# Moving the later Strassen weight sums out of the first pair's tail into the second pair's group loop, with staging in the free end of the hidden buffer

A Trainium2 kernel in raw Bass, reviewed for correctness before it was run.

## The reference

~~~python
import numpy as np
import jax
import jax.numpy as jnp
def _softmax(x, axis=-1):
    return jax.nn.softmax(x, axis=axis)
def _gelu(x):
    return jax.nn.gelu(x, approximate=True)
def _silu(x):
    return jax.nn.silu(x)
def _sigmoid(x):
    return jax.nn.sigmoid(x)
def _layernorm(x, axis=-1, eps=1e-05):
    m = jnp.mean(x, axis=axis, keepdims=True)
    v = jnp.var(x, axis=axis, keepdims=True)
    return (x - m) / jnp.sqrt(v + eps)
def _scatter_add(tgt, idx, src, axis=0):
    return tgt.at[idx].add(src)
def _segment_sum(src, seg, n):
    return jax.ops.segment_sum(src, seg, n)
kernel_name = 'mk_recurrent_d1_jaxref_r4_6749d9'
def setup_inputs(seed: int=0):
    np.random.seed(seed)
    _w = jnp.asarray
    def _L0_attn_setup():
        import jax, jax.numpy as jnp
        import numpy as np
        D_MODEL = 512
        N_HEADS = 16
        HEAD_DIM = D_MODEL // N_HEADS
        SCALE = HEAD_DIM ** (-0.5)
        key = jax.random.key(seed)
        ks = jax.random.split(key, 9)
        B, L, D = (4, 1024, D_MODEL)
        s = 1.0 / np.sqrt(D)
        inp = {'x': jax.random.normal(ks[0], (B, L, D), dtype=jnp.float32)}
        inp['Wq'] = jax.random.normal(ks[1], (D, D), dtype=jnp.float32) * s
        inp['bq'] = jnp.zeros((D,), dtype=jnp.float32)
        inp['Wk'] = jax.random.normal(ks[2], (D, D), dtype=jnp.float32) * s
        inp['bk'] = jnp.zeros((D,), dtype=jnp.float32)
        inp['Wv'] = jax.random.normal(ks[3], (D, D), dtype=jnp.float32) * s
        inp['bv'] = jnp.zeros((D,), dtype=jnp.float32)
        inp['Wo'] = jax.random.normal(ks[4], (D, D), dtype=jnp.float32) * s
        inp['bo'] = jnp.zeros((D,), dtype=jnp.float32)
        return inp
    _L0_attn_in = _L0_attn_setup()
    def _L0_ffn_setup():
        import jax, jax.numpy as jnp
        import numpy as np
        HIDDEN = 512
        INTER = 2048
        SCALE = 64.0
        def fwht(x):
            orig_shape = x.shape
            n = orig_shape[-1]
            x = x.reshape(-1, n)
            h = 1
            while h < n:
                x = x.reshape(-1, n // (2 * h), 2, h)
                a, b = (x[:, :, 0, :], x[:, :, 1, :])
                x = jnp.stack([a + b, a - b], axis=2).reshape(-1, n)
                h *= 2
            return (x / jnp.sqrt(jnp.asarray(n, x.dtype))).reshape(orig_shape)
        key = jax.random.key(seed)
        ks = jax.random.split(key, 8)
        inp = jax.random.normal(ks[0], (4, 512, HIDDEN), dtype=jnp.float32)
        SU_ug = jnp.where(jax.random.bernoulli(ks[1], 0.5, (HIDDEN,)), 1.0, -1.0).astype(jnp.float32)
        SU_dp = jnp.where(jax.random.bernoulli(ks[2], 0.5, (INTER,)), 1.0, -1.0).astype(jnp.float32)
        Wscale_ug = jax.random.uniform(ks[3], (2 * INTER,), jnp.float32, 0.5, 1.5)
        Wscale_dp = jax.random.uniform(ks[4], (HIDDEN,), jnp.float32, 0.5, 1.5)
        W_up = jax.random.normal(ks[5], (INTER, HIDDEN), dtype=jnp.float32) * 0.02
        W_gate = jax.random.normal(ks[6], (INTER, HIDDEN), dtype=jnp.float32) * 0.02
        W_down = jax.random.normal(ks[7], (HIDDEN, INTER), dtype=jnp.float32) * 0.02
        return {'input': inp, 'SU_ug': SU_ug, 'SU_dp': SU_dp, 'Wscale_ug': Wscale_ug, 'Wscale_dp': Wscale_dp, 'W_up': W_up, 'W_gate': W_gate, 'W_down': W_down}
    _L0_ffn_in = _L0_ffn_setup()
    _d = {'L0_attn_x': _L0_attn_in['x'], 'L0_attn_Wq': _L0_attn_in['Wq'], 'L0_attn_bq': _L0_attn_in['bq'], 'L0_attn_Wk': _L0_attn_in['Wk'], 'L0_attn_bk': _L0_attn_in['bk'], 'L0_attn_Wv': _L0_attn_in['Wv'], 'L0_attn_bv': _L0_attn_in['bv'], 'L0_attn_Wo': _L0_attn_in['Wo'], 'L0_attn_bo': _L0_attn_in['bo'], 'L0_ffn_SU_ug': _L0_ffn_in['SU_ug'], 'L0_ffn_SU_dp': _L0_ffn_in['SU_dp'], 'L0_ffn_Wscale_ug': _L0_ffn_in['Wscale_ug'], 'L0_ffn_Wscale_dp': _L0_ffn_in['Wscale_dp'], 'L0_ffn_W_up': _L0_ffn_in['W_up'], 'L0_ffn_W_gate': _L0_ffn_in['W_gate'], 'L0_ffn_W_down': _L0_ffn_in['W_down']}
    _x0 = _d['L0_attn_x']
    _d['L0_attn_x'] = jax.random.normal(jax.random.fold_in(jax.random.key(seed), 1), (8, 512, 512), dtype=_x0.dtype)
    del _x0
    return _d
def reference(L0_attn_x, L0_attn_Wq, L0_attn_bq, L0_attn_Wk, L0_attn_bk, L0_attn_Wv, L0_attn_bv, L0_attn_Wo, L0_attn_bo, L0_ffn_SU_ug, L0_ffn_SU_dp, L0_ffn_Wscale_ug, L0_ffn_Wscale_dp, L0_ffn_W_up, L0_ffn_W_gate, L0_ffn_W_down):
    def _L0_attn_ref(x, Wq, bq, Wk, bk, Wv, bv, Wo, bo):
        import jax, jax.numpy as jnp
        import numpy as np
        D_MODEL = 512
        N_HEADS = 16
        HEAD_DIM = D_MODEL // N_HEADS
        SCALE = HEAD_DIM ** (-0.5)
        B, L, D = x.shape
        H, Hd = (N_HEADS, HEAD_DIM)
        q = jnp.einsum('bld,ed->ble', x, Wq) + bq
        k = jnp.einsum('bld,ed->ble', x, Wk) + bk
        v = jnp.einsum('bld,ed->ble', x, Wv) + bv
        phi_q = jax.nn.elu(q) + 1.0
        phi_k = jax.nn.elu(k) + 1.0
        phi_q = phi_q.reshape(B, L, H, Hd)
        phi_k = phi_k.reshape(B, L, H, Hd)
        v = v.reshape(B, L, H, Hd)
        kv_sum = jnp.cumsum(phi_k * v, axis=1)
        context = (phi_q * kv_sum).reshape(B, L, D) * SCALE
        return jnp.einsum('bld,ed->ble', context, Wo) + bo
    def _L0_ffn_ref(input, SU_ug, SU_dp, Wscale_ug, Wscale_dp, W_up, W_gate, W_down):
        import jax, jax.numpy as jnp
        import numpy as np
        HIDDEN = 512
        INTER = 2048
        SCALE = 64.0
        def fwht(x):
            orig_shape = x.shape
            n = orig_shape[-1]
            x = x.reshape(-1, n)
            h = 1
            while h < n:
                x = x.reshape(-1, n // (2 * h), 2, h)
                a, b = (x[:, :, 0, :], x[:, :, 1, :])
                x = jnp.stack([a + b, a - b], axis=2).reshape(-1, n)
                h *= 2
            return (x / jnp.sqrt(jnp.asarray(n, x.dtype))).reshape(orig_shape)
        n = SU_ug.shape[0]
        x = input.reshape(-1, n)
        x = fwht(x * SU_ug) / SCALE
        x_up = x @ W_up.T * (Wscale_ug[:INTER] * SCALE)
        x_gate = x @ W_gate.T * (Wscale_ug[INTER:] * SCALE)
        x = jax.nn.silu(x_gate) * x_up
        x = fwht(x * SU_dp) / SCALE
        x = x @ W_down.T * (Wscale_dp * SCALE)
        return x.reshape(input.shape)
    x = L0_attn_x
    xn = _layernorm(x, axis=-1)
    s = _L0_attn_ref(xn, L0_attn_Wq, L0_attn_bq, L0_attn_Wk, L0_attn_bk, L0_attn_Wv, L0_attn_bv, L0_attn_Wo, L0_attn_bo)
    g = _silu(_L0_ffn_ref(xn, L0_ffn_SU_ug, L0_ffn_SU_dp, L0_ffn_Wscale_ug, L0_ffn_Wscale_dp, L0_ffn_W_up, L0_ffn_W_gate, L0_ffn_W_down))
    x = x + s * g
    return x
_drawn_inputs = setup_inputs
def setup_inputs(seed=0):
    import zlib
    import numpy as np
    out = dict(_drawn_inputs(seed))
    spreads = {'L0_attn_bq': (0.0, 0.305),
     'L0_attn_bk': (0.0, 0.281),
     'L0_attn_bv': (0.0, 0.1),
     'L0_attn_bo': (0.0, 0.8)}
    factors = {}
    for name, (base, spread) in spreads.items():
        noise = np.random.default_rng([zlib.crc32(name.encode()), seed]).standard_normal(out[name].shape)
        drawn = base * np.exp(spread * noise) if base else spread * noise
        out[name] = jnp.asarray(drawn.astype(out[name].dtype))
    for name, factor in factors.items():
        out[name] = (out[name] * factor).astype(out[name].dtype)
    return out
~~~

## The kernel before

This version passed the check below.

Parts that the change does not touch are left out, as marked.

~~~python
from contextlib import ExitStack
import concourse.bass as bass
from concourse import mybir
F32 = mybir.dt.float32
F16 = mybir.dt.float16
BF16 = mybir.dt.bfloat16
I32 = mybir.dt.int32
ALU = mybir.AluOpType
ACT = mybir.ActivationFunctionType
AX_X = mybir.AxisListType.X
REDUCE_MAX = bass.bass_isa.ReduceOp.max
P = 128
CHUNKS, T, D = 8, 512, 512
F = 2048
HEAD_DIM = D // 16
KB = D // P
TB = T // P
NI = F // P
EPS = 1e-5
PAIRS = CHUNKS // 2
FP = NI // 2
QKV_GROUPS = 6
GROUPS = QKV_GROUPS + 2 * FP
LOADS = GROUPS + 2 * (KB + 1)
RING = (1, 2, 3, 4, 0)
X_SCALE = 256.0
TOP, TOP_SUM = 14, 12
TINY, TINY_ROOT = 27, 77
TINY_SQUARE = 2.0 ** -100
EXPONENT = 0x7F800000
ROOT_BITS = 127 << 22
INVERSE_ROOT_BITS, NEWTON_STEPS = 0x5F3759DF, 3
MARGIN = 1.02
BK, BV, BQ, SU_UG, SU_DP, WS_GATE, WS_UP = 0, 4, 8, 12, 16, 32, 48
VECS = 64
K, V, Q, O = range(4)
IS_GATE, IS_UP = 3, 4
GATE, UP = 0, 1
HI, LO = 0, 1
B11, B21, B22, T1, T2, T3, T4 = range(7)
B12 = T1
PLAIN_B = ((B11, B12), (B21, B22))
S1, S2, S3, S4, A11, A12, A22 = range(7)
P1, P6, P7, P4, P5, P3, P2 = range(7)
FACTORS = ((A11, B11), (S2, T2), (S3, T3), (A22, T4), (S1, T1), (S4, B22), (A12, B21))
CHAIN_BANKS, LEFT_BANKS, RIGHT_BANKS = (0, 1), (2, 3), (4, 5)
FIRST_BLOCKS = ((0, B11), (0, B21), (1, B11), (1, B21), (0, B12), (0, B22), (1, B12), (1, B22))
FIRST_CHUNKS = (0, 1)
FIRST_TOKENS = {B11: 0, B21: 1, B12: 2, B22: 3}
ROW_OF, CHUNK_OF = (0, 1, 1, 0), (0, 1, 0, 1)
TILE_OF = tuple(2 * r + c for r, c in zip(ROW_OF, CHUNK_OF))
C11, C22, C21, C12 = range(4)
PLAIN_BANKS = (0, 1, 2, 3)
FOLD_BANK, DOWN_FOLD_BANK, NORM_BANK = (4, 5), (6, 7), 7
D_BANK = (7, 0, 1, 2)
R_BANK = (3, 4, 5, 6)
QUADS = (0, 2, 1, 3)
DOWN_FROM, DOWN_EVERY = 20, 16
SCALE_DOWN_AT, FOLD_DOWN_AT, TAKE_DOWN_AT = 4, (7, 9, 11, 13), (9, 11, 13, 14)
DOWN_HIGH_AT, DOWN_LOW_AT = 14, 15
S_TILES = (2, 6, 10) + tuple(4 * g + 1 for g in range(6, GROUPS))
S_EARLY = len(S_TILES)
S_OWN = 3
EARLY_STORES = (3, 5)
def kind_of(g):
    return g % 3 if g < QKV_GROUPS else IS_GATE + (g - QKV_GROUPS) % 2
ON_ACT = (K, Q, IS_GATE)
def tiles_before(p, g):
    return 4 * (p * sum(kind_of(j) in ON_ACT for j in range(GROUPS)) + sum(kind_of(j) in ON_ACT for j in range(g)))
def nth(p, g):
    return GROUPS * (p - 1) + g
def group_order(g):
    if g == 0:
        return [(0, P1), (0, P2), (0, P6), (0, P5), (0, P7), (1, P1)]
    head = [(g - 1, P4), (g, P6), (g - 1, P3), (g, P2), (g, P7)]
# ... lines 76 to 78 left out
ORDER = [at for g in range(GROUPS) for at in group_order(g)]
# ... lines 80 to 88 left out
def build(nc, x, wk_t, wv_t, wq_t, wo_t, ug_t, down_t, vecs, rows, ident_in, hada_in, out):
    scr_g = nc.dram_tensor("scr_g", (GROUPS, P, 4096), F16, kind="Internal").ap()
    scr_f = nc.dram_tensor("scr_f", (2 * FP, P, 1024), F32, kind="Internal").ap()
    scr_d = nc.dram_tensor("scr_d", (KB, P, KB, 1024), F16, kind="Internal").ap()
    scr_o = nc.dram_tensor("scr_o", (P, 4096), F16, kind="Internal").ap()
    with ExitStack() as ctx_stack:
        def sb(name, shape, dt=F32):
            return ctx_stack.enter_context(nc.sbuf_tensor(name, shape, dt))
        def sem(name):
            return ctx_stack.enter_context(nc.semaphore(name))
        h_all = sb("h_all", [P, FP * 2048])
        raw_ug = h_all[:, :].rearrange("p (i m k n) -> p i m k n", i=FP, m=2, k=KB)
        h = h_all[:, :].bitcast(F16).rearrange("p (i t s n) -> p i t s n", i=FP, t=4, s=2)
        ring = sb("ring", [P, 5, 4096], F16)
        xops = sb("xops", [P, 2, 2, 7, 512], F16)
        work = sb("work", [P, 14, 512])
        x_ln, t_sums, b12 = work[:, 0:8, :], work[:, 8:12, :], work[:, 12, :]
        ctx = sb("ctx", [P, 9, 512])
        x_res = sb("x_res", [P, TB, 512])
        gate_g = sb("gate_g", [P, 2, 512])
        s_f = sb("s_f", [P, 2, 512])
        row = sb("row", [P, 2, D])
        bo_row, ws_row = row[:, 0, :], row[:, 1, :]
        ident, hada = sb("ident", [P, P]), sb("hada", [P, P])
        vec = sb("vec", [P, VECS])
        raw_attn = [ctx[:, 0:4, :], ctx[:, 5:9, :], x_res[:, :, :]]
        raw_o = x_res[:, :, :]
        fly = x_res[:, :, :].rearrange("p a n -> p (a n)").rearrange("p (m k n) -> p m k n", m=2, k=KB)
# ... lines 117 to 124 left out
        M_SU, M_GATE, M_UP, M_COEF, M_DOWN = 4, 5, 6, 7, 8
# ... lines 126 to 128 left out
        pw = sb("pw", [P, NI])
        s_attn, i_attn = sb("s_attn", [P, 4]), sb("i_attn", [P, 4])
        bv_in = sb("bv_in", [P, KB])
        s_ug, i_ug = sb("s_ug", [P, 2]), sb("i_ug", [P, 2])
# ... lines 133 to 146 left out
        bank = [ctx_stack.enter_context(nc.psum_tensor(f"bank{i}", [P, 512], F32)) for i in range(8)]
# ... lines 148 to 170 left out
        attn_hi, ug_hi, piece_made = sem("attn_hi"), sem("ug_hi"), sem("piece_made")
        s_summed, s_hi, s_made = sem("s_summed"), sem("s_hi"), sem("s_made")
        d_squared, d_bounded, d_flown = sem("d_squared"), sem("d_bounded"), sem("d_flown")
        d_folded, d_scaled, d_hi, d_made = sem("d_folded"), sem("d_scaled"), sem("d_hi"), sem("d_made")
# ... lines 175 to 180 left out
        copied, summed = sem("copied"), sem("summed")
        act_tiles, phi_made, kv_made, scanned = sem("act_tiles"), sem("phi_made"), sem("kv_made"), sem("scanned")
        ctx_made = sem("ctx_made")
        ctx_max_ready, ctx_max_all_ready, ctx_split = sem("ctx_max_ready"), sem("ctx_max_all_ready"), sem("ctx_split")
        h_made, h_hi, h_ready = sem("h_made"), sem("h_hi"), sem("h_ready")
        quad_done, o_done = sem("quad_done"), sem("o_done")
        z_ready, gate_ready, o_read, out_ready = sem("z_ready"), sem("gate_ready"), sem("o_read"), sem("out_ready")
        block = ctx_stack.enter_context(nc.Block())
        def half_slot(n):
            return ring[:, n // 2, 2048 * (n % 2):2048 * (n % 2) + 2048]
        def first_piece(n):
            return half_slot(n % 3).rearrange("p (s k r n) -> p s k r n", s=2, k=KB, r=2)
        s_raw = half_slot(3).bitcast(F32).rearrange("p (k r n) -> p k r n", k=KB, r=2)
        s_sum = half_slot(4).bitcast(F32).rearrange("p (o k n) -> p o k n", o=4, k=2)
        s_out = half_slot(5).rearrange("p (s m) -> p s m", s=2)
        def weight_of(slot, s, b, kk):
            if b < A11:
                return ring[:, slot, 2048:4096].rearrange("p (s o k n) -> p s o k n", s=2, o=4, k=2)[:, s, b, kk, :]
            plain = ring[:, slot, 0:2048].rearrange("p (s k r n) -> p s k r n", s=2, k=KB, r=2)
            return plain[:, s, kk + (0 if b == A11 else 2), 1 if b == A22 else 0, :]
        def quad(slot):
            return ring[:, slot, :].rearrange("p (e k s n) -> p e k s n", e=KB, k=KB, s=2)
        def o_weight(slot):
            return ring[:, slot, :].rearrange("p (k s n) -> p k s n", k=KB, s=2)
        def raw_down(e):
            return ring[:, 3 + e % 2, :].bitcast(F32).rearrange("p (k n) -> p k n", k=NI)
        def free_tokens(b0, b1, dt):
# ... lines 208 to 214 left out
        def ctx_s(n):
            return ctx[:, n, :].bitcast(F16).rearrange("p (s n) -> p s n", s=2)
        def tokens(c):
            return x[c, :, :].rearrange("(t p) d -> p t d", p=P)
        def attn_rows(w, fp):
            return w.rearrange("p k (r f n) -> p f k r n", r=2, f=2)[:, fp, :, :, :]
        def tile(g, j):
# ... lines 222 to 264 left out
        def _(sp):
# ... lines 266 to 270 left out
            def store_piece(n):
                sp.wait_ge(piece_made, n + 1)
                sp.dma_start(scr_g[n, :, 0:2048], half_slot(n % 3)).then_inc(piece_stored[n % 3], 16)
            def load_down(e):
                if e == 1:
# ... lines 276 to 283 left out
            def load_first_quad(n):
# ... lines 285 to 287 left out
                elif n >= 2:
                    sp.wait_ge(quad_done, n - 1)
                src = scr_d[QUADS[n % KB], :, :, :].rearrange("p e n -> p (e n)")
                sp.dma_start(ring[:, 3 + n % 2, :], src).then_inc(slot_loaded[3 + n % 2], 16)
            def wait_used(p, n):
# ... lines 293 to 295 left out
                elif q < KB:
                    sp.wait_ge(quad_done, KB * (2 * p + cc) + q + 1)
                else:
                    sp.wait_ge(o_done, TB * (2 * p + cc + 1))
            def load(p, n):
                slot, q = slot_of(p, n), (n - GROUPS) % (KB + 1)
                if p > 1 or n >= len(RING):
                    before = LOADS * (p - 1) + n - len(RING)
                    wait_used(1 + before // LOADS, before % LOADS)
                elif slot in (3, 4):
                    sp.wait_ge(quad_done, 7 + slot - 3)
                elif slot == 0:
                    sp.wait_ge(o_done, 2 * TB)
                    sp.wait_ge(o_stored, 16)
                else:
                    sp.wait_ge(s_stored, 16 * GROUPS)
                    for s in range(3):
                        sp.wait_ge(piece_stored[s], 16 * len(range(s, GROUPS, 3)))
                if n < GROUPS:
                    src = scr_g[n, :, :]
                elif q < KB:
                    src = scr_d[QUADS[q], :, :, :].rearrange("p e n -> p (e n)")
                else:
                    src = scr_o
                sp.dma_start(ring[:, slot, :], src).then_inc(slot_loaded[slot], 16)
            def load_x(p):
                sp.wait_ge(h_ready, 32 * p)
                for c in range(2):
                    sp.dma_start(x_ln[:, TB * c:TB * c + TB, :], tokens(2 * p + c)).then_inc(x_ln_loaded[c], 16)
            def load_res(c):
                for t in range(TB):
# ... lines 327 to 341 left out
            for m, w in ((K, wk_t), (V, wv_t), (Q, wq_t)):
                sp.dma_start(raw_attn[m], w).then_inc(attn_raw_loaded[m], 16)
                if m == K:
                    sp.dma_start(vec[:, :], vecs).then_inc(vec_loaded, 16)
# ... lines 346 to 353 left out
            for n in range(GROUPS):
# ... lines 355 to 364 left out
                if n == GROUPS - 3:
                    sp.wait_ge(flown, FP)
                    sp.dma_start(raw_o, wo_t).then_inc(attn_raw_loaded[O], 16)
            load_first_quad(0)
# ... lines 369 to 380 left out
            for p in range(1, PAIRS):
                for n in range(LOADS):
                    load(p, n)
                    if n == len(RING) - 1:
                        store(2 * p - 1)
                        load_res(2 * p)
                    if n == GROUPS + 4 and p < PAIRS - 1:
                        load_x(p + 1)
                store(2 * p)
# ... lines 390 to 394 left out
        def _(pool):
            pool.memset(minus_half[:, :], -0.5).then_inc(halves_set, 1)
            pool.wait_ge(halves_set, 1)
            def rstd_of(p):
                pool.wait_ge(var_ready, p)
                pool.tensor_tensor(rstd[:, :], var_eps[:, :], minus_half[:, :], ALU.pow).then_inc(rstd_ready, 1)
            def all_max(a, b):
                return pool.partition_all_reduce(amax_all[:, a:b], amax[:, a:b], P, REDUCE_MAX)
            def ctx_max_of(p):
                pool.wait_ge(ctx_max_ready, p + 1)
                pool.partition_all_reduce(ctx_max_all[:, :], ctx_max[:, 8:9], P, REDUCE_MAX) \
                    .then_inc(ctx_max_all_ready, 1)
            def down_bound(e):
                pool.wait_ge(d_squared, e + 1)
                all_max(M_DOWN + e, M_DOWN + e + 1).then_inc(d_bounded, 1)
            def load_blocks(n):
                if n < S_OWN:
                    return
                if n > S_OWN:
                    pool.wait_ge(s_summed, n)
                if n < QKV_GROUPS:
                    m, fp = n % 3, n // 3
                    w = attn_rows((wk_t, wv_t, wq_t)[m], fp)
                    for k in range(KB):
                        pool.dma_start(s_raw[:, k, :, :], w[:, k, :, :]).then_inc(s_loaded, 16)
                else:
                    for q in (2 * (n - QKV_GROUPS), 2 * (n - QKV_GROUPS) + 1):
                        pool.wait_ge(stage_stored[q % 4], 16 * (q // 4 + 1))
                    pool.dma_start(s_raw.rearrange("p k r n -> p (k r n)"), scr_f[n - QKV_GROUPS, :, :]) \
                        .then_inc(s_loaded, 16)
            def store_sums(n):
                pool.wait_ge(s_made, n + 1)
                pool.dma_start(scr_g[n, :, 2048:4096], half_slot(5)).then_inc(s_stored, 16)
            for m in (K, V, Q):
                pool.wait_ge(attn_squared, m + 1)
                all_max(m, m + 1).then_inc(attn_bounded, 1)
            load_blocks(0)
            for n in range(GROUPS):
                if n + 1 < GROUPS:
                    load_blocks(n + 1)
                store_sums(n)
                if n == 2:
                    pool.wait_ge(max_ready, 1)
                    all_max(M_SU, M_UP + 1).then_inc(max_all_ready, 1)
                    pool.wait_ge(max_ready, 2)
                    all_max(M_COEF, M_COEF + 1).then_inc(max_all_ready, 1)
                    down_bound(0)
                elif n in (5, 9, 13):
                    down_bound((n - 1) // 4)
                if n == S_EARLY - 1:
                    pool.wait_ge(o_max_ready, 1)
                    all_max(O, O + 1).then_inc(o_bounded, 1)
                    ctx_max_of(0)
                if n == S_EARLY + 1:
                    rstd_of(1)
            for p in range(1, PAIRS):
                if p > 1:
                    rstd_of(p)
                ctx_max_of(p)
        @block.scalar
        def _(act):
            def square_attn(m):
                act.wait_ge(attn_raw_loaded[m], 16)
                if m:
                    act.wait_ge(attn_squared, m)
                act.activation(attn_unkept(), raw_attn[m].rearrange("p a n -> p (a n)"), ACT.Square,
                               accum_out=amax[:, m:m + 1]).then_inc(attn_squared, 1)
            def first_x_high(a):
                kk, b = FIRST_BLOCKS[a]
                act.wait_ge(xp_done, 4 if a < 4 else 8)
                src = bank[(R_BANK if kk else D_BANK)[FIRST_TOKENS[b]]]
                act.activation(xops[:, kk, HI, b, :], src[:, :], ACT.Copy).then_inc(x_hi, 1)
            def x_high(p, kk):
                n = 2 * p + kk
# ... lines 469 to 475 left out
                else:
                    act.wait_ge(t_made, 4 * (n - 2))
                act.activation(b12, bank[R_BANK[2]][:, :], ACT.Copy).then_inc(b12_copied, 1)
                for b, r in ((B11, 0), (B21, 1), (B22, 3)):
                    act.activation(xops[:, kk, HI, b, :], bank[R_BANK[r]][:, :], ACT.Copy).then_inc(x_hi, 1)
            def t_high(p, kk):
                n = 2 * p + kk
                act.wait_ge(t_made, 4 * (n - 2) + 4)
                act.activation(xops[:, kk, HI, T1:T4 + 1, :], t_sums, ACT.Copy).then_inc(x_hi, 1)
            def wait_half_slot(n):
                if n >= 3:
                    act.wait_ge(plain_done, 4 * n - 8)
                    act.wait_ge(piece_stored[n % 3], 16 * (n // 3))
            def attn_high(n):
# ... lines 490 to 492 left out
                act.activation(first_piece(n)[:, HI, :, :, :], attn_rows(raw_attn[m], n // 3), ACT.Copy,
                               scale=s_attn[:, m:m + 1]).then_inc(attn_hi, 1)
            def square(i):
                act.wait_ge(ug_loaded[i], 16)
# ... lines 497 to 500 left out
            def ug_high(n, second):
                q, k0 = 2 * (n - QKV_GROUPS) + second, 0 if second else 2
                act.wait_ge(fold_done, q + 1)
                if q < 4:
                    act.wait_ge(normed, FP)
                else:
                    act.wait_ge(stage_stored[q % 4], 16 * (q // 4))
# ... lines 508 to 510 left out
                for k in range(2):
                    at, m = slice(256 * k, 256 * k + 256), (n - QKV_GROUPS) % 2
                    last = act.activation(stage(q)[:, at], bank[FOLD_BANK[q % 2]][:, at], ACT.Copy,
                                          scale=su_out[:, m, k0 + k:k0 + k + 1])
                last.then_inc(stage_made, 1)
                wait_half_slot(n)
                act.wait_ge(stage_made, q + 1)
                act.activation(first_piece(n)[:, HI, k0:k0 + 2, :, :].rearrange("p k r n -> p (k r n)"), stage(q),
                               ACT.Copy).then_inc(ug_hi, 1)
            def s_high(n):
                act.wait_ge(s_summed, n + 1)
                if n:
                    act.wait_ge(s_stored, 16 * n)
                src = s_sum.rearrange("p o k n -> p (o k n)")
                if n < QKV_GROUPS:
                    last = act.activation(s_out[:, HI, :], src, ACT.Copy, scale=s_attn[:, n % 3:n % 3 + 1])
                else:
                    last = act.activation(s_out[:, HI, :], src, ACT.Copy)
                last.then_inc(s_hi, 1)
            def square_down(e):
                act.wait_ge(d_loaded[e], 16)
                if e:
                    act.wait_ge(d_squared, e)
                act.activation(down_squares, raw_down(e).rearrange("p (r k) n -> p r (k n)", r=KB), ACT.Square,
                               accum_out=amax[:, M_DOWN + e:M_DOWN + e + 1]).then_inc(d_squared, 1)
            def down_high(e):
                for a in range(2):
                    act.wait_ge(d_scaled, 4 * e + 2 * a + 2)
                    if not a:
                        act.wait_ge(d_folded, 4 * e + 4)
                    act.activation(made_down(e)[:, 8 * a:8 * a + 8, HI, :].rearrange("p (r k) n -> p r k n", r=2),
                                   fly_down[:, 2 * a:2 * a + 2, :, :], ACT.Copy).then_inc(d_hi, 1)
            def o_high():
                act.wait_ge(o_scaled, 1)
                act.wait_ge(plain_done, 4 * GROUPS)
                act.wait_ge(piece_stored[0], 16 * 8)
                act.wait_ge(piece_stored[1], 16 * 7)
                act.activation(o_weight(0)[:, :, HI, :], raw_o, ACT.Copy, scale=s_attn[:, O:O + 1]).then_inc(o_hi, 1)
            def copy_sum(p, g, n):
                j = (C11, C12, C22)[n]
                act.wait_ge(product_done, products_to(p, g, (P1, P6, P7)[n]))
                wait_free(act, p, g, j)
                act.activation(tile(g, j), chain_bank(g)[:, :], ACT.Copy).then_inc(copied, 1)
            def take_k_or_q(p, g, j):
                m, fp = g % 3, g // 3
# ... lines 556 to 566 left out
            def take_gate(p, g, j):
# ... lines 568 to 571 left out
                if p == 0 or j == C21:
                    wait_free(act, p, g, j)
                act.activation(tile(g, j), src, ACT.Silu, scale=gate_out[:, at:at + 1]).then_inc(act_tiles, 1)
            def hidden_high(p, g, j):
                i = (g - QKV_GROUPS) // 2
                act.wait_ge(h_made, 32 * p + 4 * i + j + 1)
                if p:
                    act.wait_ge(quad_done, 2 * KB * p)
                act.activation(h[:, i, TILE_OF[j], HI, :], tile(g, j), ACT.Copy).then_inc(h_hi, 1)
            def take(p, g, j):
                kind = kind_of(g)
# ... lines 583 to 632 left out
            for a in range(8):
                first_x_high(a)
            square_attn(V)
            square_attn(Q)
            attn_high(1)
            square(0)
            square(1)
            act.wait_ge(vec_loaded, 16)
            for g in range(GROUPS):
                first_group(g)
            late_high(4 * GROUPS - 2)
            late_high(4 * GROUPS - 1)
            s_high(S_EARLY)
            o_high()
            s_high(S_EARLY + 1)
            silu_outs(0)
            x_high(1, 0)
            t_high(1, 0)
            s_high(S_EARLY + 2)
            x_high(1, 1)
            t_high(1, 1)
            silu_outs(1)
            for p in range(1, PAIRS):
                for g in range(GROUPS):
                    group(p, g)
                for j in (C22, C21, C12):
                    take(p, GROUPS - 1, j)
                if p < PAIRS - 1:
                    x_high(p + 1, 0)
                    t_high(p + 1, 0)
                silu_outs(2 * p)
                if p < PAIRS - 1:
                    x_high(p + 1, 1)
                    t_high(p + 1, 1)
                silu_outs(2 * p + 1)
        @block.vector
        def _(dve):
            class Chain:
# ... lines 671 to 676 left out
            prep = Chain(prep_step)
            def pow2(src, factor, scale, inverse, top=TOP, least=TINY):
                t = pw[:, 0:src.free_size()]
                prep.after(dve.tensor_scalar(t, src, factor, None, ALU.mult))
                prep.after(dve.tensor_scalar(t.bitcast(I32), t.bitcast(I32), EXPONENT, None, ALU.bitwise_and))
                prep.after(dve.tensor_scalar(inverse.bitcast(I32), t.bitcast(I32), float(least << 23),
                                             -float(top << 23), ALU.max, ALU.add))
                prep.after(dve.tensor_scalar(scale.bitcast(I32), inverse.bitcast(I32), -1.0,
                                             float(254 << 23), ALU.mult, ALU.add))
            def root_scale(src, scale, inverse, top, least):
                t = pw[:, 0:src.free_size()]
                prep.after(dve.tensor_scalar(t, src, MARGIN * MARGIN, None, ALU.mult))
# ... lines 689 to 726 left out
            def normalise(t):
                dve.tensor_scalar(x_ln[:, t, :], x_ln[:, t, :], mean_var[:, t, 0:1], rstd[:, t:t + 1],
                                  ALU.subtract, ALU.mult).then_inc(xn_ready, 1)
            def normalise_pair(p):
                dve.wait_ge(rstd_ready, p)
# ... lines 732 to 741 left out
            def x_sums(p, kk):
# ... lines 743 to 747 left out
                if kk:
                    dve.wait_ge(x_ready, n)
                dve.tensor_tensor(t_sums[:, 0, :], b12, r[0], ALU.subtract).then_inc(t_made, 1)
                dve.tensor_tensor(xops[:, kk, LO, B11, :], r[0], xops[:, kk, HI, B11, :], ALU.subtract)
                dve.wait_ge(x_hi, 4 * n + 3)
                dve.tensor_tensor(t_sums[:, 2, :], r[3], b12, ALU.subtract).then_inc(t_made, 1)
                dve.wait_ge(t_made, m + 1)
                dve.tensor_tensor(t_sums[:, 1, :], r[3], t_sums[:, 0, :], ALU.subtract).then_inc(t_made, 1)
                dve.tensor_tensor(xops[:, kk, LO, B21, :], r[1], xops[:, kk, HI, B21, :], ALU.subtract)
                dve.wait_ge(t_made, m + 3)
                dve.tensor_tensor(t_sums[:, 3, :], r[1], t_sums[:, 1, :], ALU.subtract).then_inc(t_made, 1)
                dve.tensor_tensor(xops[:, kk, LO, B22, :], r[3], xops[:, kk, HI, B22, :], ALU.subtract) \
                    .then_inc(x_read, 1)
            def t_low(p, kk):
# ... lines 762 to 768 left out
                last.then_inc(x_ready, 1)
            def add(p, g, j):
                at, m = ((right_bank(g), P2), (left_bank(g), P5), None, (left_bank(g), P3))[j]
                dve.wait_ge(product_done, products_to(p, g, m))
                dve.wait_ge(copied, 3 * nth(p, g) + (1, 3, 0, 2)[j])
                dve.tensor_tensor(tile(g, j), at[:, :], tile(g, j), ALU.add).then_inc(summed, 1)
            def feature(p, g, j):
                n = 16 * p + 8 * (g // 3) + (4 if g % 3 == Q else 0) + j
# ... lines 777 to 808 left out
            def hidden_low(p, g, j):
# ... lines 810 to 813 left out
                dve.wait_ge(h_hi, 32 * p + 4 * i + j + 1)
                dve.tensor_tensor(at[:, LO, :], tile(g, j), at[:, HI, :], ALU.subtract).then_inc(h_ready, 1)
            def use(p, g, j):
                kind = kind_of(g)
# ... lines 818 to 836 left out
            def split_ctx(p, n):
                at = ctx_s(n)
                if n:
                    dve.wait_ge(ctx_split, 8 * p + n)
                prep.after(dve.tensor_scalar(at[:, HI, :], ctx_f(n), s_c[:, 0:1], None, ALU.mult))
                dve.scalar_tensor_tensor(at[:, LO, :], ctx_f(n), s_c[:, 0:1], at[:, HI, :],
                                         ALU.mult, ALU.subtract).then_inc(ctx_split, 1)
            def weight_scale(m):
                dve.wait_ge(attn_bounded, m + 1)
                root_scale(amax_all[:, m:m + 1], s_attn[:, m:m + 1], i_attn[:, m:m + 1], TOP_SUM, TINY_ROOT)
                prep.after(dve.tensor_scalar(i_attn[:, m:m + 1], i_attn[:, m:m + 1], 1.0 / X_SCALE, None, ALU.mult))
                if m == V:
                    dve.wait_ge(vec_loaded, 16)
                    prep.after(dve.tensor_scalar(bv_in[:, :], vec[:, BV:BV + KB], s_attn[:, V:V + 1], X_SCALE,
                                                 ALU.mult, ALU.mult))
                dve.sem_inc(attn_scaled, 1)
            def attn_low(n):
                m = n % 3
                at = first_piece(n)
                dve.wait_ge(attn_hi, n + 1)
                dve.scalar_tensor_tensor(at[:, LO, :, :, :], attn_rows(raw_attn[m], n // 3), s_attn[:, m:m + 1],
                                         at[:, HI, :, :, :], ALU.mult, ALU.subtract).then_inc(piece_made, 1)
            def ug_low(n, second):
                q, k0 = 2 * (n - QKV_GROUPS) + second, 0 if second else 2
                at = first_piece(n)[:, :, k0:k0 + 2, :, :].rearrange("p s k r n -> p s (k r n)")
                dve.wait_ge(ug_hi, q + 1)
                last = dve.tensor_tensor(at[:, LO, :], stage(q), at[:, HI, :], ALU.subtract)
                if second:
                    last.then_inc(piece_made, 1)
            def s_sums(n):
                src = attn_rows(raw_attn[n], 0) if n < S_OWN else s_raw
                a11, a12, a21, a22 = (src[:, k:k + 2, r, :] for r in range(2) for k in (0, 2))
                if n < S_OWN:
                    dve.wait_ge(attn_raw_loaded[n], 16)
                elif n < QKV_GROUPS:
                    dve.wait_ge(s_loaded, 64 * (n - S_OWN + 1))
                else:
                    dve.wait_ge(s_loaded, 64 * (QKV_GROUPS - S_OWN) + 16 * (n - QKV_GROUPS + 1))
                if n:
                    dve.wait_ge(s_made, n)
                prep.after(dve.tensor_tensor(s_sum[:, S1, :, :], a21, a22, ALU.add))
                dve.tensor_tensor(s_sum[:, S3, :, :], a11, a21, ALU.subtract)
                prep.after(dve.tensor_tensor(s_sum[:, S2, :, :], s_sum[:, S1, :, :], a11, ALU.subtract))
                dve.tensor_tensor(s_sum[:, S4, :, :], a12, s_sum[:, S2, :, :], ALU.subtract).then_inc(s_summed, 1)
            def s_low(n):
                src = s_sum.rearrange("p o k n -> p (o k n)")
                dve.wait_ge(s_hi, n + 1)
                if n < QKV_GROUPS:
                    m = n % 3
                    last = dve.scalar_tensor_tensor(s_out[:, LO, :], src, s_attn[:, m:m + 1], s_out[:, HI, :],
                                                    ALU.mult, ALU.subtract)
                else:
                    last = dve.tensor_tensor(s_out[:, LO, :], src, s_out[:, HI, :], ALU.subtract)
                last.then_inc(s_made, 1)
            def read_norms():
                dve.wait_ge(normed, FP)
                dve.tensor_scalar(norms[:, :], bank[NORM_BANK][:, 0:2 * NI], MARGIN, TINY_SQUARE,
                                  ALU.mult, ALU.max).then_inc(norms_read, 1)
                dve.wait_ge(norms_read, 1)
                root(norms[:, :])
                dve.wait_ge(vec_loaded, 16)
                prep.after(absmax(amax[:, M_SU:M_SU + 1], vec[:, SU_UG:SU_UG + KB]))
                dve.tensor_reduce(amax[:, M_GATE:M_UP + 1], norms[:, :].rearrange("p (m i) -> p m i", m=2),
                                  AX_X, ALU.max).then_inc(max_ready, 1)
            def scale_gate_up():
# ... lines 902 to 1002 left out
            def o_low():
                at = o_weight(0)
                dve.wait_ge(o_hi, 1)
                dve.scalar_tensor_tensor(at[:, :, LO, :], raw_o, s_attn[:, O:O + 1], at[:, :, HI, :],
                                         ALU.mult, ALU.subtract).then_inc(o_made, 1)
            def gate_argument(c, t):
                dve.wait_ge(quad_done, KB * c + KB)
                dve.tensor_tensor(gate_g[:, t % 2, :], bank[D_BANK[t]][:, :], ws_row, ALU.mult).then_inc(z_ready, 1)
            def out_scale():
                prep.after(dve.tensor_scalar(o_out[:, :], i_c[:, :], o_in[:, 0:1], None, ALU.mult))
            def gated(c, t):
# ... lines 1014 to 1016 left out
                dve.scalar_tensor_tensor(s_f[:, t % 2, :], bank[R_BANK[t]][:, :], o_out[:, 0:1], bo_row,
                                         ALU.mult, ALU.add).then_inc(o_read, 1)
                dve.wait_ge(o_read, 4 * c + t + 1)
                dve.wait_ge(gate_ready, 4 * c + t + 1)
                prep.after(dve.tensor_tensor(s_f[:, t % 2, :], s_f[:, t % 2, :], gate_g[:, t % 2, :], ALU.mult))
            def residual(c, t):
                dve.wait_ge(x_res_loaded[t], 16 * (c + 1))
                dve.tensor_tensor(x_res[:, t, :], x_res[:, t, :], s_f[:, t % 2, :], ALU.add).then_inc(out_ready, 1)
            def outputs(c):
                if c == 0:
                    for s in range(4):
                        dve.wait_ge(stage_stored[s], 16 * FP)
                gate_argument(c, 0)
                gate_argument(c, 1)
# ... lines 1031 to 1096 left out
            def last_sums(p):
# ... lines 1098 to 1101 left out
                hidden_low(p, g, C22)
                add(p, g, C12)
                use(p, g, C12)
                hidden_low(p, g, C21)
# ... lines 1106 to 1115 left out
            attn_low(0)
            for a in range(8):
                first_x_low(a)
            weight_scale(V)
            attn_low(1)
            weight_scale(Q)
            for g in range(GROUPS):
                first_group(g)
            o_absmax()
            for j in range(4):
                hidden_low(0, GROUPS - 1, j)
            ctx_absmax(0)
            s_sums(S_EARLY)
            o_scale()
            ctx_scale(0)
            s_low(S_EARLY)
            for n in range(4):
                split_ctx(0, n)
            o_low()
            s_sums(S_EARLY + 1)
            for n in range(4, 8):
                split_ctx(0, n)
            s_low(S_EARLY + 1)
            out_scale()
            ln_stats(1)
            normalise_pair(1)
            outputs(0)
            s_sums(S_EARLY + 2)
            x_sums(1, 0)
            t_low(1, 0)
            s_low(S_EARLY + 2)
            x_sums(1, 1)
            t_low(1, 1)
            outputs(1)
            for p in range(1, PAIRS):
                for g in range(GROUPS):
                    group(p, g)
                last_sums(p)
                ctx_absmax(p)
                if p < PAIRS - 1:
                    ln_stats(p + 1)
                    normalise_pair(p + 1)
                ctx_scale(p)
                for n in range(8):
                    split_ctx(p, n)
                if p < PAIRS - 1:
                    x_sums(p + 1, 0)
                    t_low(p + 1, 0)
                out_scale()
                outputs(2 * p)
# ... lines 1166 to 1170 left out
        def _(pe):
            def plain_tile(g, j):
                at, r, c = first_piece(g), ROW_OF[j], CHUNK_OF[j]
                terms = [(kk, dh, s, xs) for kk in range(2) for dh in range(2) for s, xs in ((HI, HI), (HI, LO), (LO, HI))]
                for n, (kk, dh, s, xs) in enumerate(terms):
                    mm = pe.matmul(plain_bank(g, j)[:, :], at[:, s, 2 * dh + kk, r, :],
# ... lines 1177 to 1330 left out
            def down_part(c, a, ts):
# ... lines 1332 to 1353 left out
                if ts[-1] == TB - 1:
                    mm.then_inc(quad_done, 1)
            def down_quad(c, a):
                for ts in ((0, 1), (2, 3)) if a == 0 else ((0, 1, 2, 3),):
                    down_part(c, a, ts)
            def out_product(c, t):
# ... lines 1360 to 1362 left out
                if t == 0:
# ... lines 1364 to 1368 left out
                    if p == 0 and cc == 0:
                        wait_taken(pe, 0, GROUPS - 1, PLAIN_BANKS.index(R_BANK[0]))
                        pe.wait_ge(stage_made, 4 * FP)
                    elif p == 0:
                        pe.wait_ge(x_ready, 4)
# ... lines 1374 to 1411 left out
def kernel(**inputs):
# ... lines 1413 to 1442 left out
    args = [nc.dram_tensor(k, v.shape, mybir.dt.from_np(v.dtype), kind="ExternalInput").ap()
            for k, v in arrays.items()]
    args.append(nc.dram_tensor("out", (CHUNKS, T, D), F32, kind="ExternalOutput").ap())
# ... lines 1446 to 1449 left out
~~~

## The change

The change shortens the first pair by computing only 14 of the 22 groups' weight sums (S1 to S4, split high and low) early, instead of 19. The remaining eight are made during pair 1, one per group from group 2 on. They are staged in the last two blocks of `h_all`, which are idle between pair 0's down products and pair 1's late hidden tiles. Each pair 1 load of a late group waits for its own sum to be stored, and the Pool bounds move to match the new tile schedule.

~~~diff
--- before.py
+++ after.py
@@ -57,10 +57,11 @@
 QUADS = (0, 2, 1, 3)
 DOWN_FROM, DOWN_EVERY = 20, 16
 SCALE_DOWN_AT, FOLD_DOWN_AT, TAKE_DOWN_AT = 4, (7, 9, 11, 13), (9, 11, 13, 14)
 DOWN_HIGH_AT, DOWN_LOW_AT = 14, 15
-S_TILES = (2, 6, 10) + tuple(4 * g + 1 for g in range(6, GROUPS))
+S_TILES = (2, 6, 10) + tuple(4 * g + 1 for g in range(8, 19))
 S_EARLY = len(S_TILES)
+S_LATE_FROM = 2
 S_OWN = 3
 EARLY_STORES = (3, 5)
 def kind_of(g):
     return g % 3 if g < QKV_GROUPS else IS_GATE + (g - QKV_GROUPS) % 2
@@ -97,8 +98,9 @@
         def sem(name):
             return ctx_stack.enter_context(nc.semaphore(name))
         h_all = sb("h_all", [P, FP * 2048])
         raw_ug = h_all[:, :].rearrange("p (i m k n) -> p i m k n", i=FP, m=2, k=KB)
+        h_late = h_all[:, 2048 * (FP - 2):].bitcast(F16)
         h = h_all[:, :].bitcast(F16).rearrange("p (i t s n) -> p i t s n", i=FP, t=4, s=2)
         ring = sb("ring", [P, 5, 4096], F16)
         xops = sb("xops", [P, 2, 2, 7, 512], F16)
         work = sb("work", [P, 14, 512])
@@ -189,11 +191,16 @@
         def half_slot(n):
             return ring[:, n // 2, 2048 * (n % 2):2048 * (n % 2) + 2048]
         def first_piece(n):
             return half_slot(n % 3).rearrange("p (s k r n) -> p s k r n", s=2, k=KB, r=2)
-        s_raw = half_slot(3).bitcast(F32).rearrange("p (k r n) -> p k r n", k=KB, r=2)
-        s_sum = half_slot(4).bitcast(F32).rearrange("p (o k n) -> p o k n", o=4, k=2)
-        s_out = half_slot(5).rearrange("p (s m) -> p s m", s=2)
+        def sum_part(n, a):
+            return half_slot(3 + a) if n < S_EARLY else h_late[:, 2048 * a:2048 * a + 2048]
+        def s_raw(n):
+            return sum_part(n, 0).bitcast(F32).rearrange("p (k r n) -> p k r n", k=KB, r=2)
+        def s_sum(n):
+            return sum_part(n, 1).bitcast(F32).rearrange("p (o k n) -> p o k n", o=4, k=2)
+        def s_out(n):
+            return sum_part(n, 2).rearrange("p (s m) -> p s m", s=2)
         def weight_of(slot, s, b, kk):
             if b < A11:
                 return ring[:, slot, 2048:4096].rearrange("p (s o k n) -> p s o k n", s=2, o=4, k=2)[:, s, b, kk, :]
             plain = ring[:, slot, 0:2048].rearrange("p (s k r n) -> p s k r n", s=2, k=KB, r=2)
@@ -307,11 +314,13 @@
                 elif slot == 0:
                     sp.wait_ge(o_done, 2 * TB)
                     sp.wait_ge(o_stored, 16)
                 else:
-                    sp.wait_ge(s_stored, 16 * GROUPS)
+                    sp.wait_ge(s_stored, 16 * S_EARLY)
                     for s in range(3):
                         sp.wait_ge(piece_stored[s], 16 * len(range(s, GROUPS, 3)))
+                if p == 1 and S_EARLY <= n < GROUPS:
+                    sp.wait_ge(s_stored, 16 * (n + 1))
                 if n < GROUPS:
                     src = scr_g[n, :, :]
                 elif q < KB:
                     src = scr_d[QUADS[q], :, :, :].rearrange("p e n -> p (e n)")
@@ -409,45 +418,47 @@
                 all_max(M_DOWN + e, M_DOWN + e + 1).then_inc(d_bounded, 1)
             def load_blocks(n):
                 if n < S_OWN:
                     return
-                if n > S_OWN:
+                if n == S_EARLY:
+                    pool.wait_ge(quad_done, 2 * KB)
+                elif n > S_OWN:
                     pool.wait_ge(s_summed, n)
                 if n < QKV_GROUPS:
                     m, fp = n % 3, n // 3
                     w = attn_rows((wk_t, wv_t, wq_t)[m], fp)
                     for k in range(KB):
-                        pool.dma_start(s_raw[:, k, :, :], w[:, k, :, :]).then_inc(s_loaded, 16)
+                        pool.dma_start(s_raw(n)[:, k, :, :], w[:, k, :, :]).then_inc(s_loaded, 16)
                 else:
                     for q in (2 * (n - QKV_GROUPS), 2 * (n - QKV_GROUPS) + 1):
                         pool.wait_ge(stage_stored[q % 4], 16 * (q // 4 + 1))
-                    pool.dma_start(s_raw.rearrange("p k r n -> p (k r n)"), scr_f[n - QKV_GROUPS, :, :]) \
+                    pool.dma_start(s_raw(n).rearrange("p k r n -> p (k r n)"), scr_f[n - QKV_GROUPS, :, :]) \
                         .then_inc(s_loaded, 16)
             def store_sums(n):
                 pool.wait_ge(s_made, n + 1)
-                pool.dma_start(scr_g[n, :, 2048:4096], half_slot(5)).then_inc(s_stored, 16)
+                pool.dma_start(scr_g[n, :, 2048:4096], sum_part(n, 2)).then_inc(s_stored, 16)
             for m in (K, V, Q):
                 pool.wait_ge(attn_squared, m + 1)
                 all_max(m, m + 1).then_inc(attn_bounded, 1)
             load_blocks(0)
             for n in range(GROUPS):
-                if n + 1 < GROUPS:
+                if n + 1 < GROUPS and n + 1 != S_EARLY:
                     load_blocks(n + 1)
                 store_sums(n)
                 if n == 2:
                     pool.wait_ge(max_ready, 1)
                     all_max(M_SU, M_UP + 1).then_inc(max_all_ready, 1)
                     pool.wait_ge(max_ready, 2)
                     all_max(M_COEF, M_COEF + 1).then_inc(max_all_ready, 1)
                     down_bound(0)
-                elif n in (5, 9, 13):
-                    down_bound((n - 1) // 4)
+                elif n in (3, 7, 11):
+                    down_bound((n + 1) // 4)
                 if n == S_EARLY - 1:
                     pool.wait_ge(o_max_ready, 1)
                     all_max(O, O + 1).then_inc(o_bounded, 1)
                     ctx_max_of(0)
-                if n == S_EARLY + 1:
                     rstd_of(1)
+                    load_blocks(S_EARLY)
             for p in range(1, PAIRS):
                 if p > 1:
                     rstd_of(p)
                 ctx_max_of(p)
@@ -520,13 +531,13 @@
             def s_high(n):
                 act.wait_ge(s_summed, n + 1)
                 if n:
                     act.wait_ge(s_stored, 16 * n)
-                src = s_sum.rearrange("p o k n -> p (o k n)")
+                src = s_sum(n).rearrange("p o k n -> p (o k n)")
                 if n < QKV_GROUPS:
-                    last = act.activation(s_out[:, HI, :], src, ACT.Copy, scale=s_attn[:, n % 3:n % 3 + 1])
-                else:
-                    last = act.activation(s_out[:, HI, :], src, ACT.Copy)
+                    last = act.activation(s_out(n)[:, HI, :], src, ACT.Copy, scale=s_attn[:, n % 3:n % 3 + 1])
+                else:
+                    last = act.activation(s_out(n)[:, HI, :], src, ACT.Copy)
                 last.then_inc(s_hi, 1)
             def square_down(e):
                 act.wait_ge(d_loaded[e], 16)
                 if e:
@@ -641,21 +652,20 @@
             for g in range(GROUPS):
                 first_group(g)
             late_high(4 * GROUPS - 2)
             late_high(4 * GROUPS - 1)
-            s_high(S_EARLY)
             o_high()
-            s_high(S_EARLY + 1)
             silu_outs(0)
             x_high(1, 0)
             t_high(1, 0)
-            s_high(S_EARLY + 2)
             x_high(1, 1)
             t_high(1, 1)
             silu_outs(1)
             for p in range(1, PAIRS):
                 for g in range(GROUPS):
                     group(p, g)
+                    if p == 1 and S_EARLY <= S_EARLY + g - S_LATE_FROM < GROUPS:
+                        s_high(S_EARLY + g - S_LATE_FROM)
                 for j in (C22, C21, C12):
                     take(p, GROUPS - 1, j)
                 if p < PAIRS - 1:
                     x_high(p + 1, 0)
@@ -863,9 +873,10 @@
                 last = dve.tensor_tensor(at[:, LO, :], stage(q), at[:, HI, :], ALU.subtract)
                 if second:
                     last.then_inc(piece_made, 1)
             def s_sums(n):
-                src = attn_rows(raw_attn[n], 0) if n < S_OWN else s_raw
+                src = attn_rows(raw_attn[n], 0) if n < S_OWN else s_raw(n)
+                to = s_sum(n)
                 a11, a12, a21, a22 = (src[:, k:k + 2, r, :] for r in range(2) for k in (0, 2))
                 if n < S_OWN:
                     dve.wait_ge(attn_raw_loaded[n], 16)
                 elif n < QKV_GROUPS:
@@ -873,21 +884,21 @@
                 else:
                     dve.wait_ge(s_loaded, 64 * (QKV_GROUPS - S_OWN) + 16 * (n - QKV_GROUPS + 1))
                 if n:
                     dve.wait_ge(s_made, n)
-                prep.after(dve.tensor_tensor(s_sum[:, S1, :, :], a21, a22, ALU.add))
-                dve.tensor_tensor(s_sum[:, S3, :, :], a11, a21, ALU.subtract)
-                prep.after(dve.tensor_tensor(s_sum[:, S2, :, :], s_sum[:, S1, :, :], a11, ALU.subtract))
-                dve.tensor_tensor(s_sum[:, S4, :, :], a12, s_sum[:, S2, :, :], ALU.subtract).then_inc(s_summed, 1)
+                prep.after(dve.tensor_tensor(to[:, S1, :, :], a21, a22, ALU.add))
+                dve.tensor_tensor(to[:, S3, :, :], a11, a21, ALU.subtract)
+                prep.after(dve.tensor_tensor(to[:, S2, :, :], to[:, S1, :, :], a11, ALU.subtract))
+                dve.tensor_tensor(to[:, S4, :, :], a12, to[:, S2, :, :], ALU.subtract).then_inc(s_summed, 1)
             def s_low(n):
-                src = s_sum.rearrange("p o k n -> p (o k n)")
+                src, to = s_sum(n).rearrange("p o k n -> p (o k n)"), s_out(n)
                 dve.wait_ge(s_hi, n + 1)
                 if n < QKV_GROUPS:
                     m = n % 3
-                    last = dve.scalar_tensor_tensor(s_out[:, LO, :], src, s_attn[:, m:m + 1], s_out[:, HI, :],
+                    last = dve.scalar_tensor_tensor(to[:, LO, :], src, s_attn[:, m:m + 1], to[:, HI, :],
                                                     ALU.mult, ALU.subtract)
                 else:
-                    last = dve.tensor_tensor(s_out[:, LO, :], src, s_out[:, HI, :], ALU.subtract)
+                    last = dve.tensor_tensor(to[:, LO, :], src, to[:, HI, :], ALU.subtract)
                 last.then_inc(s_made, 1)
             def read_norms():
                 dve.wait_ge(normed, FP)
                 dve.tensor_scalar(norms[:, :], bank[NORM_BANK][:, 0:2 * NI], MARGIN, TINY_SQUARE,
@@ -1124,33 +1135,31 @@
             o_absmax()
             for j in range(4):
                 hidden_low(0, GROUPS - 1, j)
             ctx_absmax(0)
-            s_sums(S_EARLY)
             o_scale()
             ctx_scale(0)
-            s_low(S_EARLY)
             for n in range(4):
                 split_ctx(0, n)
             o_low()
-            s_sums(S_EARLY + 1)
             for n in range(4, 8):
                 split_ctx(0, n)
-            s_low(S_EARLY + 1)
             out_scale()
             ln_stats(1)
             normalise_pair(1)
             outputs(0)
-            s_sums(S_EARLY + 2)
             x_sums(1, 0)
             t_low(1, 0)
-            s_low(S_EARLY + 2)
             x_sums(1, 1)
             t_low(1, 1)
             outputs(1)
             for p in range(1, PAIRS):
                 for g in range(GROUPS):
                     group(p, g)
+                    if p == 1 and S_EARLY <= S_EARLY + g - S_LATE_FROM < GROUPS:
+                        s_sums(S_EARLY + g - S_LATE_FROM)
+                    if p == 1 and S_EARLY <= S_EARLY + g - S_LATE_FROM - 1 < GROUPS:
+                        s_low(S_EARLY + g - S_LATE_FROM - 1)
                 last_sums(p)
                 ctx_absmax(p)
                 if p < PAIRS - 1:
                     ln_stats(p + 1)
~~~

## The check

The check is the build for the chip, then a run in the instruction-level simulator with its race detector on. The run must end, and the outputs must be finite and agree with the reference within bounds. The ways it can end:

A. it passes
B. a data race: two accesses to the same memory (SBUF, PSUM or DRAM) that nothing orders, a PSUM bank conflict among them
C. a semaphore race: a wait that different increments can meet, or an increment or clear that is not ordered with a wait and can change what the wait sees
D. deadlock or hang: instructions wait on each other for ever, whether the build finds the cycle, the simulator stops, or the run times out
E. NaN or inf turns up in an output or on the way
F. wrong values: finite, but they differ from the reference by more than the check allows
G. a read of memory that was never written or still holds another tile's data, or an access out of bounds
H. the build refuses the kernel: no space, an operand or instruction that the hardware rules do not allow, or a check of the builder such as low-precision accumulation
I. the chip stops the program with an error

## The review, before the run

**Counts.** `S_TILES` now has 3 + 11 = 14 entries, so `S_EARLY` is 14 and sums 14 to 21 are late. ACT runs `s_high(12 + g)` after groups 2 to 9 of pair 1. DVE runs `s_sums(12 + g)` after groups 2 to 9 and `s_low(11 + g)` after groups 3 to 10. Each sum is made exactly once on each engine.

**Staging space.** `h_late` starts at fp32 column 12288 and holds 8192 F16 values; the three parts use 6144. Parts 0 and 1 cover `h[:, 6]`, and part 2 covers the first half of `h[:, 7]`.
- Pair 0's PE reads are closed by `pool.wait_ge(quad_done, 2 * KB)`, which is 8, both chunks. `s_sum` and `s_out` follow transitively through `s_loaded` and `s_summed`.
- Pair 1 overwrites these blocks only at groups 19 and 21. The load of group 21 waits for `s_stored` at 16 * 22, and PE and ACT follow that load. Safe.

**Ring slots 1 and 2.** `sp.wait_ge(s_stored, 16 * S_EARLY)` covers the last early use of half slots 3 to 5; the `piece_stored` waits cover the stores from half slot 2, and PE's last reads of it are covered by the `quad_done` waits that SP passed earlier in `load_first_quad`. Safe.

**Loads of late sums.** `sp.wait_ge(s_stored, 16 * (n + 1))` guards the DRAM read of `scr_g[n]`. `s_high` waits for `16 * n`, so only one store is in flight and partial increments cannot mix. Safe.

**Pool.** Old `down_bound` points 5, 9 and 13 sat at tiles 33, 49 and 65. New points 3, 7 and 11 sit at the same tiles and give e = 1, 2, 3. `rstd_of(1)` needs only `ln_stats(1)`, which no longer waits for a late sum. `load_blocks(14)` is skipped in the loop and issued once after `rstd_of(1)`. Safe.

**DVE order in pair 1.** This place deserves the least trust. After each group the code issues
`s_sums(S_EARLY + g - S_LATE_FROM)` and only then
`s_low(S_EARLY + g - S_LATE_FROM - 1)`.
So `s_sums(n)` comes before `s_low(n - 1)` in one engine's stream. `s_sums` still holds `if n: dve.wait_ge(s_made, n)`, and the only visible increment of `s_made` is `last.then_inc(s_made, 1)` in `s_low`. Reaching n needs `s_low(0)` to `s_low(n - 1)`.

With numbers:
- Pair 0 runs `s_low(0)` to `s_low(13)`, so `s_made` is 14.
- After group 2, `s_sums(14)` waits for 14 and passes; `s_summed` becomes 15. The second condition gives 13, below `S_EARLY`, so no `s_low` runs.
- ACT runs `s_high(14)`, and `s_hi` becomes 15.
- Pool loads block 15 after `s_summed` reaches 15, then blocks in `store_sums(14)` on `s_made` 15.
- After group 3, `s_sums(15)` waits for `s_made` 15. The increment to 15 belongs to `s_low(14)`, the next call on the same queue.

The Trainium skill's page on PSUM (Partial Sum Buffer) states that the VectorE queue is strict FIFO, so `s_low(14)` cannot pass the wait. ACT then blocks in `s_high(15)` on `s_summed` 16, Pool stays at `s_made` 15, and PE runs out of evacuated banks. Nothing else can release DVE.

The old tail never had this shape: it called `s_low(S_EARLY)` before `s_sums(S_EARLY + 1)`. The wait itself is needed, because consecutive late sums share one `s_sum` buffer. The two calls must be swapped, not the wait removed.

**Numerics and shapes.** The views have the same shapes and dtypes as before. No new arithmetic and no uninitialised read was found.

**Earlier failure.** Up to group 3 of pair 1 no unordered access was found, so the stall comes first.

Chances: A 2%, B 3%, C 1%, D 92%, E 0%, F 1%, G 1%, H 0%, I 0%.
Forecast: D.

## The result

The version deadlocked.

~~~text
DeadlockException: Deadlock detected!
simulate(): machine quiescent with 24 timeline(s) still parked — deadlock:
  core 0 I-1511: parked on SemWait { wait: SyncWait { sync_type: semaphore, id: 176, ant_name: Some("s_summed"), wait_mode: sem_ge_imm, wait_value: Some(16), wait_reg: None }, receive_overhead_ns: 4 }
  core 0 I-289: parked on SemWait { wait: SyncWait { sync_type: semaphore, id: 201, ant_name: Some("product_done"), wait_mode: sem_ge_imm, wait_value: Some(37), wait_reg: None }, receive_overhead_ns: 0 }
  core 0 I-4090: parked on SemWait { wait: SyncWait { sync_type: semaphore, id: 178, ant_name: Some("s_made"), wait_mode: sem_ge_imm, wait_value: Some(15), wait_reg: None }, receive_overhead_ns: 7 }
  core 0 I-4092: parked on DeviceAcquire { device: Engine { engine: DVE, component: WAIT_STAGE }, role: OTHER, parts: DeviceParts { mask: 65535, mode: 0 } }
  core 0 I-4093: parked on DeviceAcquire { device: Engine { engine: DVE, component: WAIT_STAGE }, role: OTHER, parts: DeviceParts { mask: 65535, mode: 0 } }
  core 0 I-4095: parked on DeviceAcquire { device: Engine { engine: DVE, component: WAIT_STAGE }, role: OTHER, parts: DeviceParts { mask: 65535, mode: 0 } }
  core 0 I-4097: parked on DeviceAcquire { device: Engine { engine: DVE, component: WAIT_STAGE }, role: OTHER, parts: DeviceParts { mask: 65535, mode: 0 } }
  core 0 I-4099: parked on DeviceAcquire { device: Engine { engine: DVE, component: WAIT_STAGE }, role: OTHER, parts: DeviceParts { mask: 65535, mode: 0 } }
  core 0 I-4101: parked on DeviceAcquire { device: Engine { engine: DVE, component: WAIT_STAGE }, role: OTHER, parts: DeviceParts { mask: 65535, mode: 0 } }
  core 0 I-4103: parked on DeviceAcquire { device: Engine { engine: DVE, component: WAIT_STAGE }, role: OTHER, parts: DeviceParts { mask: 65535, mode: 0 } }
  core 0 I-679: parked on SemWait { wait: SyncWait { sync_type: semaphore, id: 178, ant_name: Some("s_made"), wait_mode: sem_ge_imm, wait_value: Some(15), wait_reg: None }, receive_overhead_ns: 8 }
  core 0 I-8291: parked on DeviceAcquire { device: Engine { engine: PE, component: WAIT_STAGE }, role: OTHER, parts: DeviceParts { mask: 65535, mode: 0 } }
  core 0 I-8291: parked on SemWait { wait: SyncWait { sync_type: semaphore, id: 202, ant_name: Some("copied"), wait_mode: sem_ge_imm, wait_value: Some(14), wait_reg: None }, receive_overhead_ns: 29 }
  core 0 I-8292: parked on DeviceAcquire { device: Engine { engine: PE, component: WAIT_STAGE }, role: OTHER, parts: DeviceParts { mask: 65535, mode: 0 } }
[cut]
~~~

## The repair

A later version passed the same check. Against the failing version:

~~~diff
--- before.py
+++ after.py
@@ -1149,22 +1149,22 @@
             outputs(0)
             x_sums(1, 0)
             t_low(1, 0)
             x_sums(1, 1)
             t_low(1, 1)
             outputs(1)
             for p in range(1, PAIRS):
                 for g in range(GROUPS):
                     group(p, g)
+                    if p == 1 and S_EARLY <= S_EARLY + g - S_LATE_FROM - 1 < GROUPS:
+                        s_low(S_EARLY + g - S_LATE_FROM - 1)
                     if p == 1 and S_EARLY <= S_EARLY + g - S_LATE_FROM < GROUPS:
                         s_sums(S_EARLY + g - S_LATE_FROM)
-                    if p == 1 and S_EARLY <= S_EARLY + g - S_LATE_FROM - 1 < GROUPS:
-                        s_low(S_EARLY + g - S_LATE_FROM - 1)
                 last_sums(p)
                 ctx_absmax(p)
                 if p < PAIRS - 1:
                     ln_stats(p + 1)
                     normalise_pair(p + 1)
                 ctx_scale(p)
                 for n in range(8):
                     split_ctx(p, n)
                 if p < PAIRS - 1:
~~~

## Why

The fault is the order of two calls in the vector engine's pair loop. In the failing version the body reads, in this order:

`s_sums(S_EARLY + g - S_LATE_FROM)`
`s_low(S_EARLY + g - S_LATE_FROM - 1)`

With `S_EARLY` 14 and `S_LATE_FROM` 2, these are `s_sums(12 + g)` followed by `s_low(11 + g)`. So sum n is started before the low half of sum n - 1 is made. But `s_sums` contains `if n: dve.wait_ge(s_made, n)`, and `s_made` is raised by `last.then_inc(s_made, 1)` in `s_low`. The waiter stands above its own holder in one in-order stream.

Events in pair 1:

1. After group 2, `s_sums(14)` needs `s_made` 14, which the fourteen sums of pair 0 supply. It raises `s_summed` to 15. The `s_low` condition gives 13, below 14, so no `s_low` is issued.
2. ACT runs `s_high(14)` after its group 2. Pool passes `pool.wait_ge(s_summed, n)` for n = 15, issues the load, and stops in `store_sums(14)` at `s_made` 15.
3. After group 3, DVE reaches `s_sums(15)`. It passes its `s_loaded` wait, which stands first, and stops at `s_made` 15. The call that would raise it, `s_low(14)`, is next in the same stream.

The message matches:
- I-4090 waits for `s_made` 15, with DVE instructions queued behind it on `WAIT_STAGE`. That is `s_sums(15)`.
- I-679 also waits for `s_made` 15. The other waiter on that semaphore is Pool's `pool.wait_ge(s_made, n + 1)`, with n = 14.
- I-1511 waits for `s_summed` 16. Pool is held earlier, so this is ACT's `act.wait_ge(s_summed, n + 1)` in `s_high(15)`.
- I-8291 on PE waits for `copied` 14. By the count in `add`, 3 * nth + 2 with nth = 4, that is the second copy of group 4. ACT makes it in `copy_sum`, and ACT is parked after group 3.

The last two are consequences. ACT waits for DVE, PE waits for ACT, and DVE waits for an instruction behind itself.

The repair moves the two `s_low` lines above the two `s_sums` lines and shows no other edit. After group 3, `s_low(14)` needs `s_hi` 15, which ACT's `s_high(14)` gives without needing any later DVE work on sums. It raises `s_made` to 15, and `s_sums(15)` passes. At the ends of the range, group 2 still issues only `s_sums(14)` and group 10 only `s_low(21)`.

This is a cure. The `s_made` wait stays and still protects the single late `s_sum` buffer, which `s_low(n - 1)` reads and `s_sums(n)` overwrites. Deleting that wait would also have freed the queue. But with the calls in the failing order it would have let `s_sums(15)` overwrite sum 14 before its low half was made (not run).

Every other part of the change stays as it was in the version that passed: the staging in `h_late`, the `s_stored` waits, the Pool bounds at 3, 7 and 11, and the ACT placement. None of them causes the failure.

The evidence does not name the engine of I-289, which waits for `product_done` 37. By elimination it is probably SP, held in `wait_used`, whose lines are partly left out. The list is also cut, with 14 of 24 parked timelines printed.

## On a chip

Yes, it would hang the chip (not run): the increment stands behind the wait in VectorE's own queue. This rests on the code, on the Trainium skill's page on PSUM (Partial Sum Buffer), which calls that queue strict FIFO, and on its page on Debugging Trainium Hangs, which lists unsatisfiable semaphore waits as a cause of hangs.

## The review in hindsight

The review was right in both letter and cause. The deciding step was to put real numbers into the new DVE calls: `s_sums(15)` after group 3 needs `s_made` 15, and the increment to 15 "belongs to `s_low(14)`, the next call on the same queue." It also predicted the ACT wait on `s_summed` 16 and the Pool wait on `s_made` 15, and both appear in the message. Its remedy, to swap the calls and keep the wait, is the repair that passed.

There is one gap in a place called safe. For the staging space it cites the load of group 21, which waits for `s_stored` 16 * 22. That covers `h[:, 7]`. But `h[:, 6]` is rewritten from group 19, whose load waits only for 16 * 20. What protects that block, as far as the printed code shows, is program order on each engine together with the `h_made` and `h_hi` waits between ACT and DVE: the last ACT and DVE staging uses of it are `s_high(21)` after group 9 and `s_low(21)` after group 10. The conclusion holds, but the line quoted for it does not carry it.

## What to carry to other kernels

When a two-stage step is software-pipelined inside one engine's loop, write out the calls of the first two trips and check that every semaphore a call waits on is raised earlier in that same stream or by another engine that can still run. With a single staging buffer whose producer and consumer share one queue, the consumer of item n - 1 must be issued before the producer of item n. If the wait that guards the buffer blocks on an increment behind it in its own queue, correct the order of the calls and keep the wait, since it is what protects the buffer.
